# A change to a kernel

A Trainium2 kernel in raw Bass. Each change is traced through the code before it is run; then its result is given, and at the end why.

## The inputs

The reference program's inputs, by name, type and shape:

~~~text
L0_attn_x: float32 [4, 512, 128]
L0_attn_ln_g: float32 [128]
L0_attn_ln_b: float32 [128]
L0_attn_mh_g: float32 [8, 64]
L0_attn_mh_b: float32 [8, 64]
L0_attn_W_up_l: float32 [256, 128]
L0_attn_b_up_l: float32 [256]
L0_attn_W_up_r: float32 [512, 128]
L0_attn_b_up_r: float32 [512]
L0_attn_W_down: float32 [128, 512]
L0_attn_b_down: float32 [128]
L0_attn_conv_w: float32 [4]
L0_attn_conv_b: float32 []
L0_attn_W_skip: float32 [512, 256]
L0_attn_b_skip: float32 [512]
L0_attn_W_i: float32 [8, 256]
L0_attn_b_i: float32 [8]
L0_attn_W_f: float32 [8, 256]
L0_attn_b_f: float32 [8]
L0_attn_W_o: float32 [512, 256]
L0_attn_b_o: float32 [512]
L0_attn_W_q: float32 [512, 256]
L0_attn_b_q: float32 [512]
L0_attn_W_k: float32 [512, 256]
L0_attn_b_k: float32 [512]
L0_attn_W_v: float32 [512, 256]
L0_attn_b_v: float32 [512]
L0_ffn_w_router: float32 [128, 8]
L0_ffn_w1: float32 [8, 128, 512]
L0_ffn_b1: float32 [8, 512]
L0_ffn_w2: float32 [8, 512, 128]
L0_ffn_b2: float32 [8, 128]
~~~

## The kernel

This version passes the check below. Parts that the changes do not touch are left out, as marked.

~~~python
import math
from contextlib import ExitStack
import concourse.bass as bass
from concourse import mybir
F32 = mybir.dt.float32
F32R = mybir.dt.float32r
BF16 = mybir.dt.bfloat16
I32 = mybir.dt.int32
U32 = mybir.dt.uint32
ALU = mybir.AluOpType
ACT = mybir.ActivationFunctionType
AX_X = mybir.AxisListType.X
P = 128
D = 128
NT = 16
NB = 4
NC = 4
S = NC * P
NE = 8
F = 512
# ... lines 21 to 27 stand in the diff
HID = H * HD
NP_ = H // 2
CAP = 15.0
NEG = -1.0e30
CONST = {}
# ... lines 33 to 46 left out
class Steps:
    def __init__(self, eng, sem):
        self.eng, self.sem, self.base, self.n = eng, sem, 0, 0
    def did(self, ins):
        ins.then_inc(self.sem, 1)
        self.n += 1
    def do(self, ins):
        self.did(ins)
        self.eng.wait_ge(self.sem, self.base + self.n)
    def settle(self):
        self.eng.wait_ge(self.sem, self.base + self.n)
    def loop(self, i, per):
        self.before = self.base + self.n
        self.base, self.n, self.per = self.before + i * per, 0, per
    def looped(self, count):
        assert self.n == self.per, (self.n, self.per)
        self.base, self.n = self.before + count * self.per, 0
def macaron(nc, x, consts, colpack, rowpack, w_router, w1, w2, b2, wul, wult, wurt, wqt, wkt, wskt, wvt, wot,
# ... lines 65 to 72 stand in the diff
        def sem(name):
            return ctx.enter_context(nc.semaphore(name))
        bank = [ctx.enter_context(nc.psum_tensor(f"bank{i}", [P, 512], F32)) for i in range(8)]
        with ExitStack() as first:
            def whole(name, shape):
                return first.enter_context(nc.sbuf_tensor(name, shape, F32))
            W2 = whole("W2", [P, NE, FC, D])
            BROWS = whole("BROWS", [P, 4 * HID])
            WQT, WKT, WSKT = (whole(name, [P, 2, HID]) for name in ("WQT", "WKT", "WSKT"))
            whole("UNDER_WVL", [P, 2 * HID])
            WURT = whole("WURT", [P, HID])
            WCT = whole("WCT", [P, 256])
            whole("UNDER_XTL", [P, 512])
# ... lines 86 to 92 stand in the diff
        WQL, WKL, WSKL = (sb(name, [P, 2, HID], F32R) for name in ("WQL", "WKL", "WSKL"))
        WVL, WOL, WURL = (sb(name, [P, HID], F32R) for name in ("WVL", "WOL", "WURL"))
        WCL = sb("WCL", [P, 256], F32R)
        XTL, XCL = sb("XTL", [P, 512], F32R), sb("XCL", [P, 2, 512], F32R)
        X = sb("X", [P, NT, D])
# ... lines 98 to 100 left out
        W1 = sb("W1", [P, NE, W1C])
        B2 = sb("B2", [P, NE, D])
        WR, WRC = sb("WR", [P, NE]), sb("WRC", [P, NE])
        TZ = sb("TZ", [P, D])
        FOLD = sb("FOLD", [P, 2, D])
# ... lines 106 to 110 left out
        WDT = sb("WDT", [P, FC, D])
# ... lines 112 to 123 left out
            if name in BROW:
                return BROWS[:, BROW[name]:BROW[name] + w]
            return ROWS[:, ROW[name]:ROW[name] + w]
# ... lines 127 to 133 stand in the diff
        LNA = sb("LNA", [P, 8, NT])
        EX = sb("EX", [P, NT, NE])
        OH = sb("OH", [P, NT, NE])
        RT = sb("RT", [P, 8, NT])
        TOTE = sb("TOTE", [P, NE, NT])
        INCL = sb("INCL", [P, NE, NT])
        RK = sb("RK", [P, NT, NE])
        CMP = sb("CMP", [P, NE, NT])
        EB = sb("EB", [P, 8, NE])
        BE = sb("BE", [P, 24, NE])
        EIDF = sb("EIDF", [P, 24])
# ... lines 145 to 159 stand in the diff
        SA = sb("SA", [P, 4, 6])
        LA = sb("LA", [P, 12, 4])
        YH = XNT[:, 0:2, :]
# ... lines 163 to 189 left out
        xn_flat = XN0[:, :, :].rearrange("p t w -> p (t w)")
# ... lines 191 to 202 left out
        OUT = sb("OUT", [P, HID])
        B2R = OUT[:, :].rearrange("p (j d) -> p j d", j=RING)
        OUTT = sb("OUTT", [P, FC, P])
        CREDIT = sb("CREDIT", [1, 13])
# ... lines 207 to 213 stand in the diff
        fill_made, out_stored = sem("fill_made"), sem("out_stored")
        slots_filled = [sem(f"slots_filled_{f}") for f in range(2)]
        dve_step, pool_step = sem("dve_step"), sem("pool_step")
        def per_ffn(name):
            return [sem(f"{name}_{f}") for f in range(2)]
        def per_ffn_ring(name, n=RING):
            return [[sem(f"{name}_{f}_{i}") for i in range(n)] for f in range(2)]
        var_ready, rstd_ready, xn_ready = per_ffn("var_ready"), per_ffn("rstd_ready"), per_ffn("xn_ready")
        shift_ready = per_ffn("shift_ready")
        xt_full, xt_copied, logits_full = per_ffn("xt_full"), per_ffn("xt_copied"), per_ffn("logits_full")
        shifted, exp_ready, onehot_ready = per_ffn("shifted"), per_ffn("exp_ready"), per_ffn("onehot_ready")
        ranks_full, pos_ready, scattered = per_ffn("ranks_full"), per_ffn("pos_ready"), per_ffn("scattered")
        eid_ready, xb_loaded = per_ffn("eid_ready"), per_ffn_ring("xb_loaded")
        xbt_full, xbt_copied, w1_copied = per_ffn("xbt_full"), per_ffn("xbt_copied"), per_ffn("w1_copied")
# ... lines 228 to 234 stand in the diff
        w2_loaded, w_high, w_low = sem("w2_loaded"), sem("w_high"), sem("w_low")
        xt_high, xc_high, xc_low = sem("xt_high"), sem("xc_high"), sem("xc_low")
        a_var, a_rstd, z_ready, u_ready = sem("a_var"), sem("a_rstd"), sem("z_ready"), sem("u_ready")
        ubd_ready = sem("ubd_ready")
        pj_full, pj_free = sem("pj_full"), [sem(f"pj_free_{i}") for i in range(2)]
        tr_full, tr_free = sem("tr_full"), sem("tr_free")
        tanh_ready, xc_ready, rows_ready = sem("tanh_ready"), sem("xc_ready"), sem("rows_ready")
        rth_ready, m3_ready = sem("rth_ready"), sem("m3_ready")
        dm_full, dm_free, st_full, pt_ready = sem("dm_full"), sem("dm_free"), sem("st_full"), sem("pt_ready")
        hv_full, hv_read, cs_ready, qs_ready = sem("hv_full"), sem("hv_read"), sem("cs_ready"), sem("qs_ready")
        cen_ready, sq_ready, hvar_ready = sem("cen_ready"), sem("sq_ready"), sem("hvar_ready")
        hn_ready, outg_ready = sem("hn_ready"), sem("outg_ready")
        PJ = bank[0:2]
        TR, DM = bank[2], bank[3]
        SB = bank[4:6]
        NB_ = bank[6:8]
# ... lines 251 to 253 left out
        TR_USES = ["k0", "k1", "u0", "k2", "u1", "o0", "d0", "k3", "u2", "o1", "d1", "o2", "d2", "o3", "d3"]
# ... lines 255 to 269 left out
        def tr_read_at(b, use):
            return tr_free, tr_at(b, use) + 1
        def tr_full_at(b, use):
            return tr_full, tr_at(b, use)
        block = ctx.enter_context(nc.Block())
        def over_blocks(eng, turn):
            for j in range(RING):
                turn(j, j, 0)
            with eng.Fori(1, NBLK // RING) as n:
                for j in range(RING):
                    turn(RING * n + j, j, n)
            for j in range(NBLK % RING):
                turn(NBLK // RING * RING + j, j, NBLK // RING)
        GROUPS = [[(0, NT // 2), (NT // 2, NT)], [(0, NT - 4), (NT - 4, NT)]]
        TAIL = NBLK // RING * RING
        @block.sync
        def _(sp):
# ... lines 287 to 293 stand in the diff
            sp.dma_start(K[:, FIRST:], consts[:, FIRST:KEPT]).then_inc(consts_loaded, 16)
            sp.dma_start(W1[:, :, :], w1).then_inc(ffn_loaded, 16)
            sp.dma_start(W2[:, :, :, :], w2).then_inc(ffn_loaded, 16)
            sp.dma_start(B2[:, :, :], b2.partition_broadcast(P)).then_inc(ffn_loaded, 16)
            sp.dma_start(slots[1].rearrange("(k p) w -> p k w", p=P), FILL).then_inc(slots_filled[1], 16)
            for f in range(2):
# ... lines 300 to 307 stand in the diff
                    sp.wait_ge(xbt_full[f], k + 1)
                    sp.wait_ge(idx_copied[f], k + 1)
                    load_block(k + RING, j)
                sp.wait_ge(scattered[f], 16 * NT)
                for j in range(RING):
                    load_block(j, j)
                with sp.Fori(0, TAIL // RING - 1) as n:
                    for j in range(RING):
                        turn(RING * n + j, j, n)
                for k in range(TAIL - RING, NBLK):
                    turn(k, k % RING, k // RING)
                for j in range(RING):
# ... lines 320 to 331 stand in the diff
            g = nc.gpsimd
            step = Steps(pool, pool_step)
            step.did(g.memset(MHALF[:, :], -0.5))
            def count(at, pattern, base, per_partition):
                n = math.prod(num for _, num in pattern)
                return g.iota(IO[:, at:at + n], pattern, base=base, channel_multiplier=per_partition,
# ... lines 338 to 345 left out
            step.did(g.memset(FILL, 0.0))
            step.settle()
            def rstd(f, group):
                lo, hi = GROUPS[f][group]
                pool.wait_ge(var_ready[f], group + 1)
                g.tensor_tensor(LNA[:, 5, lo:hi], LNA[:, 4, lo:hi], MHALF[:, lo:hi], ALU.pow).then_inc(rstd_ready[f], 1)
            def token_numbers(f):
                step.do(g.tensor_copy(XN[f][:, :, D], const("token")))
            def ffn(f):
                if f == 0:
                    pool.wait_ge(first_loaded, 32)
                    g.tensor_copy(FILL[:, :, D], const("fill")).then_inc(fill_made, 1)
                    rstd(0, 0)
                rstd(f, 1)
                if f == 0:
                    g.memset(ZB[:, :, :], 1.0)
                    g.memset(VX[:, :, :, :], 1.0).then_inc(cleared, 1)
# ... lines 363 to 378 stand in the diff
                                ALU.pow).then_inc(a_rstd, 1)
            def add_bdown(b):
                pool.wait_ge(u_ready, b + 1)
                g.tensor_tensor(UB[:, :, :], UB[:, :, :],
                                row("bdown", D).unsqueeze(1).to_broadcast([P, 4, D]), ALU.add).then_inc(ubd_ready, 1)
# ... lines 384 to 409 left out
            with pool.Fori(0, NB - 1) as b:
                step.loop(b, 3 * NC)
                sequence(b, False)
            step.looped(NB - 1)
            sequence(NB - 1, True)
            ffn(1)
        @block.scalar
        def _(act):
# ... lines 418 to 425 left out
            def xn_channels(f, q):
                act.wait_ge(xt_full[f], q + 1)
                a.activation(XNT[:, q, :], bank[q % 2][:, :], ACT.Copy).then_inc(xt_copied[f], 1)
            def layer_norm(f, group):
                act.wait_ge(shift_ready[f], group + 1)
                for t in range(*GROUPS[f][group]):
                    a.activation(XN[f][:, t, 0:D], X[:, t, :], ACT.Identity, scale=LNA[:, 5, t:t + 1],
                                 bias=LNA[:, 6, t:t + 1]).then_inc(xn_ready[f], 1)
            def ffn(f):
                for q in range(3 * f, 4):
                    xn_channels(f, q)
                if f == 0:
# ... lines 438 to 444 stand in the diff
                    a.activation(MASKB[:, :], const("mask"), ACT.Copy)
                    act.wait_ge(picks_ready, 1)
                    a.activation(SELQ[:, :, :].rearrange("p c (h s) -> p (c h) s", h=H),
# ... lines 448 to 450 left out
                    a.activation(WCH[:, :], bank[5][:, 0:256], ACT.Copy).then_inc(w_high, 1)
                    act.wait_ge(fold_full, 4)
                    act.wait_ge(skip_bias_ready, 1)
                    for high, i in ((WURH, 6), (WVH, 7), (WOH, 4)):
                        a.activation(high[:, :], bank[i][:, :], ACT.Copy).then_inc(w_high, 1)
                def x_block(k, j):
                    act.wait_ge(xbt_full[f], k + 1)
                    a.activation(XBT[:, j % 2, :], bank[j % 2][:, 0:P], ACT.Copy).then_inc(xbt_copied[f], 1)
                def relu(k, j):
                    act.wait_ge(h_full[f], 2 * k + 1)
                    for c in range(2):
                        ins = a.activation(HT[:, j % 2, c, :], bank[2 + j % 2][:, c * P:(c + 1) * P], ACT.Relu,
                                           bias=W1R[:, j % 2, F + c:F + c + 1])
                    ins.then_inc(relu_act[f], 1)
                def turn(k, j, n):
                    if not (isinstance(k, int) and k + 2 >= NBLK):
                        x_block(k + 2, (j + 2) % RING)
                    if not (isinstance(k, int) and k + 1 >= NBLK):
                        relu(k + 1, (j + 1) % RING)
# ... lines 470 to 476 left out
            def head_silu(b):
                act.wait_ge(xc_ready, b + 1)
                for j in range(2):
                    act.wait_ge(*pj_full_at(b, f"x{j}"))
                    i = pj_bank(f"x{j}")
                    a.activation(YH[:, j, :], PJ[i][:, :], ACT.Identity, scale=0.5, bias=HBX[:, j:j + 1])\
# ... lines 483 to 489 left out
            def head_gates(b):
                act.wait_ge(*pj_full_at(b, "gates"))
                i = pj_bank("gates")
                a.activation(TIF[:, 1, :], PJ[i][:, P:2 * P], ACT.Tanh, scale=1.0 / CAP, bias=BIF[:, 1:2])
                a.activation(TIF[:, 0, :], PJ[i][:, 0:P], ACT.Tanh, scale=1.0 / CAP, bias=BIF[:, 0:1])\
                 .then_inc(pj_free[i], 1)
            def head_qk(b, m):
# ... lines 497 to 499 left out
                a.activation(QKT[:, m, :], PJ[i][:, :], ACT.Identity, bias=col("bq", m)).then_inc(pj_free[i], 1)
            def head_columns(b):
# ... lines 502 to 505 left out
                a.activation(EW[:, :, :], cols[:, 1, :, 0:H], ACT.Exp)
                a.activation(MINB[:, :, :], per_chunk[:, 1], ACT.Copy)
                a.activation(DEC[:, :, :], per_chunk[:, 0], ACT.Exp).then_inc(dm_free, 1)
                act.wait_ge(*dm_read_at(b, "columns"))
            def take(b, c, what):
# ... lines 511 to 515 left out
                elif what == "o":
                    a.activation(OT[:, c % 2, :], PJ[i][:, :], ACT.Tanh, scale=0.5).then_inc(pj_free[i], 1)
                elif what == "r":
                    a.activation(RTH[:, :], PJ[i][:, :], ACT.Tanh, scale=0.5).then_inc(rth_ready, 1)
                else:
                    a.activation(SK[c], PJ[i][:, :], ACT.Copy).then_inc(pj_free[i], 1)
            def decays(b, c, hf):
# ... lines 523 to 525 left out
                for m in range(4):
                    h = 2 * m + hf
                    ins = a.activation(DT[:, hf, m, :], DM[:, m * P:(m + 1) * P], ACT.Exp, bias=AC[:, c, h:h + 1])
                ins.then_inc(dm_free, 1)
            def state_decays(b, c):
# ... lines 531 to 533 left out
                for m in range(4):
                    ins = a.activation(E1[:, m, :], DM[:, m * P:(m + 1) * P], ACT.Exp, bias=MINB[:, c, m:m + 1])
# ... lines 536 to 539 left out
            def out_t(b, c):
                act.wait_ge(*tr_full_at(b, f"o{c}"))
                a.activation(OUTT[:, :, :].rearrange("p m t -> p (m t)"), TR[:, :], ACT.Copy, scale=0.5)\
# ... lines 543 to 591 left out
            def split_weights():
                act.wait_ge(y_full[0], NBLK)
                act.wait_ge(attn_consts, 1)
                act.wait_ge(attn_loaded, 64)
                for high, weights, scale in ((WQH, WQT, 1.0), (WKH, WKT, HD ** -0.5), (WSKH, WSKT, 1.0)):
                    a.activation(high[:, :, :], weights[:, :, :], ACT.Copy, scale=scale).then_inc(w_high, 1)
# ... lines 598 to 611 left out
            with act.Fori(0, NB - 1) as b:
                sequence(b, False)
            sequence(NB - 1, True)
            ffn(1)
        @block.tensor
        def _(pe):
# ... lines 618 to 624 left out
            def xn_channels(f, q):
                if f == 0:
                    pe.wait_ge(x_loaded[q], 16)
                else:
                    pe.wait_ge(*tr_read_at(NB - 1 if q == 3 else NB - 2, "d3"))
                if q >= 2:
                    pe.wait_ge(xt_copied[f], q - 1)
                elif f == 1:
                    pe.wait_ge(*pj_read_at(NB - 1, PJ_USES[NPJ - 2 + q]))
                for j in range(4):
                    ins = t_.transpose(bank[q % 2][:, j * P:(j + 1) * P], X[:, 4 * q + j, :], ident)
                ins.then_inc(xt_full[f], 1)
            def logits(f, q):
                pe.wait_ge(xt_copied[f], q + 1)
                if f == 1:
                    pe.wait_ge(*dm_read_at(NB - 1, DM_USES[-1]))
                else:
                    pe.wait_ge(router_ready, 1)
                for t in range(4 * q, 4 * q + 4):
                    ins = mm(bank[3][:, t * NE:(t + 1) * NE], XNT[:, q, t % 4 * P:(t % 4 + 1) * P], WRC[:, :])
                ins.then_inc(logits_full[f], 1)
            def ffn(f):
                if f == 0:
                    pe.wait_ge(first_loaded, 32)
                    mm(bank[3][:, 2 * P:2 * P + NE], const("ones"), WR[:, :]).then_inc(router_sum, 1)
                for q in range(3 * f, 4):
                    xn_channels(f, q)
                    if q > 3 * f:
                        logits(f, q - 1)
                logits(f, 3)
                pe.wait_ge(onehot_ready[f], 1)
                oh = OH[:, :, :].rearrange("p t e -> p (t e)")
                mm(bank[2][:, 0:P], const("tri"), oh)
                mm(bank[2][:, P:2 * P], const("ones"), oh).then_inc(ranks_full[f], 1)
                if f == 0:
# ... lines 660 to 662 left out
                    for j in range(2):
                        ins = mm(bank[4][:, j * D:(j + 1) * D], WULT[:, 3 + j * P:3 + (j + 1) * P], TZ[:, :])
                    ins.then_inc(fold_full, 1)
                    pe.wait_ge(folds_ready, 2)
                    mm(bank[5][:, 0:256], TZ[:, :], WCT[:, :])
                    mm(bank[6][:, :], TZ[:, :], WURT[:, :], True, False)
                    mm(bank[6][:, :], ident[0:1, :], row("br", HID)[0:1, :], False, True).then_inc(fold_full, 1)
                    pe.wait_ge(folds_ready, 3)
                    for i, w, bias in ((7, WVT, "bv"), (4, WOT, "bo")):
                        for j in range(2):
                            mm(bank[i][:, :], FOLD[:, j, :], w[:, j, :], j == 0, False)
                        mm(bank[i][:, :], ident[0:1, :], row(bias, HID)[0:1, :], False, True).then_inc(fold_full, 1)
                    pe.wait_ge(bif_scaled, 1)
                    for i in range(2):
                        ins = mm(bank[3 - i][:, 2 * P:2 * P + 1], HEADS[32 * i:32 * i + H, :], col("bif", 0, 32 * i, 32 * i + H))
# ... lines 678 to 684 left out
                def turn_x(k, j, n):
                    pe.wait_ge(xb_loaded[f][j], 16 * (n + 1))
                    t_.transpose(bank[j % 2][:, 0:P], XB[:, j, 0:D], ident).then_inc(xbt_full[f], 1)
                def up(k, j):
                    pe.wait_ge(xbt_copied[f], k + 1)
                    pe.wait_ge(w1_copied[f], k + 1)
                    for c in range(FC):
                        ins = mm(bank[2 + j % 2 + 2 * (c // 2)][:, (c % 2) * P:(c % 2 + 1) * P],
# ... lines 693 to 695 left out
                def down(k, j, e):
                    pe.wait_ge(relu_act[f], k + 1)
                    pe.wait_ge(relu_dve[f], k + 1)
                    if not (isinstance(k, int) and k < 2):
                        pe.wait_ge(y_ready[f], k - 1)
                    for c in range(FC):
                        ins = mm(bank[6 + j % 2][:, 0:D], HT[:, j % 2, c, :], W2[:, e, c, :], c == 0, c == FC - 1)
                    ins.then_inc(y_full[f], 1)
                def turn(k, j, n):
                    e = pe.value_load(EID[0:1, bass.ds(k, 1)], min_val=0, max_val=NE - 1)
                    if not (isinstance(k, int) and k + 2 >= NBLK):
                        turn_x(k + 2, (j + 2) % RING, n + (j + 2) // RING)
                    if not (isinstance(k, int) and k + 1 >= NBLK):
                        up(k + 1, (j + 1) % RING)
# ... lines 710 to 730 left out
            def head_x(b):
                pe.wait_ge(*pj_read_at(b, "z"))
                for j in range(2):
                    at = slice(j * P, (j + 1) * P)
                    mm3(pj_wait(b, f"x{j}")[:, :], (WCH[:, at], WCL[:, at]), (XTH[:, :], XTL[:, :]))\
# ... lines 736 to 749 left out
            def head_qk(b, high, low, name, between=None):
                if name == "q":
                    pe.wait_ge(xc_low, b + 1)
                for m in range(4):
# ... lines 754 to 756 left out
                    for j in range(2):
                        at = slice(m * P, (m + 1) * P)
                        ins = mm3(dst[:, :], (high[:, j, at], low[:, j, at]), (XCH[:, j, :], XCL[:, j, :]),
# ... lines 760 to 773 left out
            def project(b, c, what):
                at = slice(c * P, (c + 1) * P)
                if what == "s":
                    parts = [((XCH[:, j, at], XCL[:, j, at]), (WSKH[:, j, :], WSKL[:, j, :])) for j in range(2)]
                else:
                    high, low = {"v": (WVH, WVL), "o": (WOH, WOL), "r": (WURH, WURL)}[what]
                    parts = [((XTH[:, at], XTL[:, at]), (high[:, :], low[:, :]))]
# ... lines 781 to 809 left out
            def from_state(b, c):
# ... lines 811 to 813 left out
                else:
                    pe.wait_ge(*tr_read_at(b, f"u{c - 1}"))
# ... lines 816 to 821 left out
            def to_state(b, c):
                pe.wait_ge(*pj_read_at(b, f"v{c}"))
                pe.wait_ge(*tr_read_at(b, f"k{c}"))
# ... lines 825 to 843 left out
            def down_out(b, c):
                dst = tr_wait(b, f"d{c}")
                for m in range(4):
                    ins = mm(dst[:, 0:D], OUTT[:, m, :], WDT[:, m, :], m == 0, m == 3)
                ins.then_inc(tr_full, 1)
            def chunk(b, c, last):
# ... lines 850 to 886 left out
                if last and c == 3:
                    for q in range(3):
                        logits(1, q)
# ... lines 890 to 923 left out
            with pe.Fori(0, NB - 1) as b:
                sequence(b, False)
            sequence(NB - 1, True)
            ffn(1)
        @block.vector
        def _(dve):
# ... lines 930 to 932 left out
            def bc(ap, shape):
                return ap.unsqueeze(len(ap.shape)).to_broadcast(shape)
            def moments(st, w, n):
                did(v.tensor_tensor(w[:, 0, :], st[:, :, 1], st[:, :, 4], ALU.add))
                did(v.tensor_tensor(w[:, 1, :], st[:, :, 1], st[:, :, 4], ALU.subtract))
                do(v.tensor_tensor(w[:, 2, :], st[:, :, 2], st[:, :, 5], ALU.add))
                did(v.tensor_scalar(w[:, 0, :], w[:, 0, :], 0.5, None, ALU.mult))
                do(v.scalar_tensor_tensor(out=w[:, 1, :], in0=w[:, 1, :], scalar=0.25, in1=w[:, 1, :],
# ... lines 941 to 952 stand in the diff
                    if f == 0 and t % 4 == 0:
                        dve.wait_ge(x_loaded[t // 4], 16)
                    did(v.bn_stats(ST[:, t, :], X[:, t, :]))
                step.settle()
                moments(ST[:, lo:hi, :], LNA[:, :, lo:hi], D)
                v.tensor_scalar(LNA[:, 4, lo:hi], LNA[:, 3, lo:hi], 1e-5, None, ALU.add).then_inc(var_ready[f], 1)
            def router():
                dve.wait_ge(router_sum, 1)
                v.scalar_tensor_tensor(out=WRC[:, :], in0=bank[3][:, 2 * P:2 * P + NE], scalar=-1.0 / D, in1=WR[:, :],
                                       op0=ALU.mult, op1=ALU.add).then_inc(router_ready, 1)
            def shift(f, group):
                lo, hi = GROUPS[f][group]
                dve.wait_ge(rstd_ready[f], group + 1)
                v.scalar_tensor_tensor(out=LNA[:, 6, lo:hi], in0=LNA[:, 0, lo:hi], scalar=-1.0, in1=LNA[:, 5, lo:hi],
                                       op0=ALU.mult, op1=ALU.mult).then_inc(shift_ready[f], 1)
            def ffn(f):
# ... lines 969 to 971 left out
                    layer_moments(0, 0)
                layer_moments(f, 1)
                if f == 0:
# ... lines 975 to 988 stand in the diff
                                        TOTE[:, :, :].rearrange("p e t -> p (e t)"), 0.0, ALU.mult, ALU.add))
                do(v.tensor_tensor(CMP[:, :, :], bc(INCL[:, :, NT - 1], [P, NE, NT]),
                                   const("thr").unsqueeze(1).to_broadcast([P, NE, NT]), ALU.is_gt))
                did(v.tensor_tensor(INCL[:, :, :], INCL[:, :, :], TOTE[:, :, :], ALU.subtract))
                do(v.tensor_reduce(EB[:, 0, :], CMP[:, :, :], AX_X, ALU.add))
                do(v.tensor_tensor_scan(EB[:, 1, :], const("ones")[:, 0:NE], EB[:, 0, :], 0.0, ALU.mult, ALU.add))
                do(v.tensor_tensor(EB[:, 2, :], EB[:, 1, :], EB[:, 0, :], ALU.subtract))
                do(v.scalar_tensor_tensor(out=INCL[:, :, :], in0=bc(EB[:, 2, :], [P, NE, NT]), scalar=float(P),
                                          in1=INCL[:, :, :], op0=ALU.mult, op1=ALU.add))
                do(v.tensor_tensor(RK[:, :, :], bank[2][:, 0:P].rearrange("p (t e) -> p t e", e=NE),
                                   INCL[:, :, :].rearrange("p e t -> p t e"), ALU.add))
# ... lines 1000 to 1017 stand in the diff
                if f == 0:
                    attn_setup()
                dve.wait_ge(ffn_loaded, 48)
                def copy_idx(k, j):
# ... lines 1022 to 1027 stand in the diff
                    if not (isinstance(k, int) and k < 2):
                        dve.wait_ge(relu_act[f], k - 1)
                        dve.wait_ge(relu_dve[f], k - 1)
                    v.tensor_copy(B2R[:, j, :], B2[:, e, :])
                    v.tensor_copy(W1R[:, j % 2, :], W1[:, e, :]).then_inc(w1_copied[f], 1)
                def relu(k, j):
                    dve.wait_ge(h_full[f], 2 * k + 2)
                    for c in range(2):
                        ins = v.tensor_scalar(HT[:, j % 2, 2 + c, :], bank[4 + j % 2][:, c * P:(c + 1) * P],
                                              W1R[:, j % 2, F + 2 + c:F + 3 + c], 0.0, ALU.add, ALU.max)
# ... lines 1038 to 1044 stand in the diff
                    if within(1):
                        relu(k + 1, (j + 1) % RING)
                        copy_idx(k + 1, (j + 1) % RING)
                    if within(3):
                        copy_w1(k + 3, (j + 3) % RING)
                    add_b2(k, j)
                copy_w1(0, 0)
                copy_w1(1, 1)
                copy_idx(0, 0)
                relu(0, 0)
                copy_w1(2, 2)
# ... lines 1056 to 1069 stand in the diff
                dve.wait_ge(counted, 1)
                do(v.tensor_scalar(WHERE[:, 0:3], IO[:, 1:4], 0.0, None, ALU.is_ge))
                do(v.tensor_reduce(where(4), WHERE[:, 0:3], AX_X, ALU.add))
                do(v.scalar_tensor_tensor(out=where(5), in0=where(4), scalar=-float(Q), in1=IO[:, 0:1],
                                          op0=ALU.mult, op1=ALU.add))
                do(v.tensor_scalar(WHERE[:, 6:9], IO[:, 4:7], where(5), None, ALU.is_le))
                do(v.tensor_reduce(where(9), WHERE[:, 6:9], AX_X, ALU.add))
# ... lines 1077 to 1079 left out
                do(v.tensor_reduce(where(11), WHERE[:, 12:15], AX_X, ALU.add))
# ... lines 1081 to 1100 left out
                did(v.tensor_tensor(rowm, rowm, bc(CMASK[:, :], [P, NC, NP_]), ALU.mult))
                did(v.tensor_scalar(DECLQ[:, :].rearrange("p (o e) -> p o e", o=2),
                                    bc(IO[:, 16:18], [P, 2, HD]), where(15), None, ALU.is_equal))
                step.settle()
            def attn_setup():
# ... lines 1106 to 1118 left out
                do(v.tensor_copy(FOLD[:, :, :].rearrange("p j c -> p (j c)"), bank[4][:, 0:2 * D]))
# ... lines 1120 to 1124 left out
                do(v.tensor_reduce(HBX[:, :], BSH[:, :, :], AX_X, ALU.add))
# ... lines 1126 to 1137 left out
                do(v.tensor_tensor(SK23[0:1, 0, :], SK23[0:1, 0, :], SKIPB[0:1, :].bitcast(F32), ALU.subtract))
# ... lines 1139 to 1141 left out
                for i in range(2):
                    did(v.tensor_copy(BIF[:, i:i + 1], bank[3 - i][:, 2 * P:2 * P + 1]))
                dve.wait_ge(w_high, 1)
                did(v.tensor_tensor(WCL[:, :], bank[5][:, 0:256], WCH[:, :].bitcast(F32), ALU.subtract))
                for n, (low, high, i) in enumerate(((WURL, WURH, 6), (WVL, WVH, 7), (WOL, WOH, 4))):
                    dve.wait_ge(w_high, n + 2)
                    did(v.tensor_tensor(low[:, :], bank[i][:, :], high[:, :].bitcast(F32), ALU.subtract))
# ... lines 1149 to 1156 left out
            def norm_moments(b):
                for j in range(4):
                    did(v.bn_stats(SA[:, j, :], X[:, bass.ds(b * 4 + j, 1), :].rearrange("p a d -> p (a d)")))
                step.settle()
                moments(SA, LA, D)
                v.tensor_scalar(LA[:, 5, :], LA[:, 3, :], 1.0 + 1e-6, 1e-11, ALU.mult, ALU.add)
                v.tensor_scalar(LA[:, 4, :], LA[:, 3, :], 1e-5, None, ALU.add).then_inc(a_var, 1)
                xs = X[:, bass.ds(b * 4, 4), :]
                do(v.tensor_tensor(UB[:, :, :], xs, bc(LA[:, 0, :], [P, 4, D]), ALU.subtract))
            def scale_norm(b):
                dve.wait_ge(a_rstd, b + 1)
                v.tensor_tensor(ZB[:, :, 1:], UB[:, :, 1:], bc(LA[:, 7, :], [P, 4, D - 1]), ALU.mult).then_inc(z_ready, 1)
                dve.wait_ge(z_ready, b + 1)
                v.tensor_tensor(UB[:, :, :], UB[:, :, :], bc(LA[:, 6, :], [P, 4, D]), ALU.mult).then_inc(u_ready, 1)
            def add_u(b):
                xs = X[:, bass.ds(b * 4, 4), :]
                dve.wait_ge(ubd_ready, b + 1)
                do(v.tensor_tensor(xs, xs, UB[:, :, :], ALU.add))
            def low_weights():
                dve.wait_ge(w_high, 5)
                did(v.tensor_tensor(WQL[:, :, :], WQT[:, :, :], WQH[:, :, :].bitcast(F32), ALU.subtract))
                dve.wait_ge(w_high, 6)
                did(v.scalar_tensor_tensor(out=WKL[:, :, :], in0=WKT[:, :, :], scalar=HD ** -0.5,
                                           in1=WKH[:, :, :].bitcast(F32), op0=ALU.mult, op1=ALU.subtract))
                dve.wait_ge(w_high, 7)
                did(v.tensor_tensor(WSKL[:, :, :], WSKT[:, :, :], WSKH[:, :, :].bitcast(F32), ALU.subtract))
                step.settle()
                v.memset(CREDIT[:, 0:1], 0.0).then_inc(w_low, 1)
            def low_xt(b):
                dve.wait_ge(xt_high, b + 1)
                v.tensor_tensor(XTL[:, :], PJ[0][:, :], XTH[:, :].bitcast(F32), ALU.subtract).then_inc(pj_free[0], 1)
            def low_xc(b):
                dve.wait_ge(xc_high, b + 1)
                dve.wait_ge(*pj_full_at(b, "gates"))
                v.tensor_tensor(XCL[:, :, :], XC[:, :, :], XCH[:, :, :].bitcast(F32), ALU.subtract).then_inc(xc_low, 1)
# ... lines 1192 to 1198 left out
            def gate_scans(b):
# ... lines 1200 to 1202 left out
                do(v.scalar_tensor_tensor(out=AG[:, 0, :], in0=TIF[:, 0, :], scalar=CAP, in1=FL[:, 0, :],
                                          op0=ALU.mult, op1=ALU.subtract))
                do(v.tensor_tensor_scan(FL[:, 1, :], AG[:, 0, :], AG[:, 0, :], NEG, ALU.max, ALU.max))
                v.tensor_tensor(ENDS[:, :, :], bc(FL[:, :, P - 1], [P, 2, NC]),
                                CMASK[:, :].unsqueeze(1).to_broadcast([P, 2, NC]), ALU.mult).then_inc(carry_ready, 1)
            def gate_rows(b):
# ... lines 1209 to 1213 left out
                do(v.tensor_reduce(PAIR[:, 1:2], MINC[:, :], AX_X, ALU.add))
                do(v.tensor_scalar(MM[:, :], FL[:, 1, :], PAIR[:, 1:2], None, ALU.max))
                did(v.tensor_copy(MHI[:, :], MM[:, :]))
                did(v.tensor_scalar(AG[:, 1, :], AG[:, 0, :], MM[:, P - 1:P], None, ALU.subtract))
                did(v.tensor_tensor(PAIR[:, 0:1], PAIR[:, 1:2], MM[:, P - 1:P], ALU.subtract))
                step.settle()
                v.tensor_tensor(GM[:, :, :], bc(PAIR[:, :], [P, 2, NC * NP_]),
# ... lines 1221 to 1227 left out
            def take_k(b, c):
# ... lines 1229 to 1231 left out
                v.tensor_tensor(KW[:, c % 2, :, :], TR[:, :].rearrange("p (h d) -> p h d", h=H),
                                bc(EW[:, c, :], [P, H, HD]), ALU.mult).then_inc(tr_free, 1)
# ... lines 1234 to 1248 left out
            def new_state(b, c):
# ... lines 1250 to 1252 left out
                do(v.tensor_tensor(CS[:, :, :], CS[:, :, :], bc(DEC[:, c, :], [P, NP_, HD + 1]), ALU.mult))
                v.tensor_tensor(CS[:, :, :], CS[:, :, :], TR[:, 0:260].rearrange("p (m d) -> p m d", m=4),
                                ALU.add).then_inc(tr_free, 1)
                dve.wait_ge(*tr_read_at(b, f"u{c}"))
            def centre(b, c):
# ... lines 1258 to 1264 left out
                do(v.reciprocal(DN[:, 1, :, :], DN[:, 0, :, :]))
                did(v.tensor_tensor(h2[:, 0], sums[0][:, :, 0:HD], bc(DN[:, 1, 0, :], [P, NP_, HD]), ALU.mult))
                step.settle()
                v.tensor_tensor(h2[:, 1], sums[1][:, :, 0:HD], bc(DN[:, 1, 1, :], [P, NP_, HD]), ALU.mult)\
# ... lines 1269 to 1274 left out
                do(v.tensor_reduce(HS[:, 0, :], H2[:, :, :], AX_X, ALU.add))
                do(v.tensor_scalar(HS[:, 0, :], HS[:, 0, :], 1.0 / HD, None, ALU.mult))
                v.tensor_tensor(H2[:, :, :], H2[:, :, :], bc(HS[:, 0, :], [P, H, HD]), ALU.subtract)\
                 .then_inc(cen_ready, 1)
            def variance(b, c):
                dve.wait_ge(sq_ready, b * NC + c + 1)
                do(v.tensor_reduce(HS[:, 1, :], SQ[:, :, :], AX_X, ALU.add))
# ... lines 1282 to 1289 left out
            def update_x(b, c):
                dve.wait_ge(*tr_full_at(b, f"d{c}"))
                t = X[:, bass.ds(b * 4 + c, 1), :].rearrange("p a d -> p (a d)")
                v.tensor_tensor(t, t, TR[:, 0:D], ALU.add).then_inc(tr_free, 1)
            def chunk(b, c, last):
# ... lines 1295 to 1315 left out
                if last and c == 2:
                    shift(1, 0)
# ... lines 1318 to 1353 left out
            with dve.Fori(0, NB - 1) as b:
                step.loop(b, PER)
                sequence(b, False)
            step.looped(NB - 1)
            sequence(NB - 1, True)
            dve.wait_ge(*tr_read_at(NB - 1, "d3"))
            ffn(1)
def _shape_constants(np):
    k = np.zeros((P, NCONST), np.float32)
    def put(name, a):
        at, w = CONST[name]
        k[:a.shape[0], at:at + w] = a
# ... lines 1366 to 1370 left out
    for part in range(3):
        k[32 * part:32 * part + H, CONST["sel"][0]:CONST["sel"][0] + H * P] = -np.repeat(np.eye(H), P, axis=1)
    put("decl", (np.arange(H)[:, None] % 2) == (np.arange(P)[None, :] >= HD))
    put("decr", (np.arange(H)[:, None] // 2) == np.arange(NP_)[None, :])
    put("rev", np.tile(NE - np.arange(NE), (P, 1)))
    put("thr", np.tile(P * np.arange(NT), (P, 1)))
    put("fill", NT * P + P * np.arange(NBLK)[None, :] + p)
    put("token", P * np.arange(NT)[None, :] + p)
    put("blk", np.tile(np.arange(24), (P, 1)))
    put("reset", np.tile(np.arange(S) % P != 0, (P, 1)))
    put("reset16", np.tile(np.arange(NE * NT) % NT != 0, (P, 1)))
    return k
def kernel(**inputs):
# ... lines 1384 to 1404 left out
    w1 = np.concatenate([a["f_w1"].transpose(1, 0, 2), a["f_b1"].reshape(NE, FC, P).transpose(2, 0, 1)], axis=2)
    arrays = {
        "x": a["x"].reshape(NT * P, D), "consts": _shape_constants(np), "colpack": cols, "rowpack": rows,
        "w_router": a["f_w_router"], "w1": w1, "w2": a["f_w2"].reshape(NE, FC, P, D).transpose(2, 0, 1, 3),
        "b2": a["f_b2"], "wul": a["W_up_l"].reshape(2, P, D).transpose(1, 0, 2),
        "wult": np.concatenate([np.zeros((P, 3), np.float32), a["W_up_l"].T], axis=1), "wurt": a["W_up_r"].T,
# ... lines 1411 to 1415 left out
    for name, v in arrays.items():
        arrays[name] = v = np.ascontiguousarray(v)
        args.append(nc.dram_tensor(name, v.shape, _mybir.dt.from_np(v.dtype), kind="ExternalInput").ap())
    args.append(nc.dram_tensor("out", (NT * P, D), F32, kind="ExternalOutput").ap())
# ... lines 1420 to 1422 left out
~~~

## The check

Each version is built for the chip and then run in the instruction-level simulator with its race detector on. The run must end, and the outputs must be finite and agree with the reference within bounds. A version can fail by a data race, a semaphore race, a deadlock, NaN or inf, wrong values, a read of memory that it has not written, or a refusal by the build. The simulator fills memory that was never written with NaN and refuses most reads of bytes that still belong to an earlier tile.

## Change 1, to the kernel above

~~~diff
--- before.py
+++ after.py
@@ -21,7 +21,7 @@
 FC = F // P
 NBLK = NT + NE - 1
 W1C = F + FC
-SLOT = D + 1
+SLOT = [D + 1, D + 2]
 RING = 4
 H = 8
 HD = 64
@@ -65,8 +65,8 @@
             wift, wdt, out):
     x_v = x.rearrange("(t p) d -> p t d", p=P)
     out_v = out.rearrange("(t p) d -> p t d", p=P)
-    slots = [nc.dram_tensor(f"slots_{f}", [NBLK * P, SLOT], F32, kind="Internal").ap() for f in range(2)]
-    by_token = [nc.dram_tensor(f"by_token_{f}", [NT * P + NBLK * P, D], F32, kind="Internal").ap() for f in range(2)]
+    slots = [nc.dram_tensor(f"slots_{f}", [NBLK * P, SLOT[f]], F32, kind="Internal").ap() for f in range(2)]
+    by_token = nc.dram_tensor("by_token", [NT * P + NBLK * P, D], F32, kind="Internal").ap()
     with ExitStack() as ctx:
         def sb(name, shape, dt=F32):
             return ctx.enter_context(nc.sbuf_tensor(name, shape, dt))
@@ -86,7 +86,7 @@
             XC = whole("XC", [P, 2, 512])
         with ExitStack() as second:
             second.enter_context(nc.sbuf_tensor("BEFORE_XN1", [P, NE * FC * D + 4 * HID], F32))
-            XN1 = second.enter_context(nc.sbuf_tensor("XN1", [P, NT, SLOT], F32))
+            XN1 = second.enter_context(nc.sbuf_tensor("XN1", [P, NT, SLOT[1]], F32))
         WQH, WKH, WSKH = (sb(name, [P, 2, HID], F32R) for name in ("WQH", "WKH", "WSKH"))
         XCH = sb("XCH", [P, 2, 512], F32R)
         WVH, WOH, WURH, XTH = (sb(name, [P, HID], F32R) for name in ("WVH", "WOH", "WURH", "XTH"))
@@ -127,7 +127,7 @@
         def col(name, i=0, lo=0, hi=P):
             return COLS[lo:hi, COL[name] + i:COL[name] + i + 1]
         ident = const("ident")
-        XN0 = sb("XN0", [P, NT, SLOT])
+        XN0 = sb("XN0", [P, NT, SLOT[0]])
         XN = [XN0, XN1]
         XNT = sb("XNT", [P, 4, 512])
         ST = sb("ST", [P, NT, 6])
@@ -145,15 +145,15 @@
         EID = sb("EID", [P, 24], I32)
         POS = sb("POS", [P, NT], U32)
         MHALF = sb("MHALF", [P, NT])
-        XB = sb("XB", [P, RING, SLOT])
-        IDX = sb("IDX", [P, RING], U32)
+        XB = sb("XB", [P, RING, SLOT[1]])
+        IDX, WT = sb("IDX", [P, RING], U32), sb("WT", [P, RING])
         XBT = sb("XBT", [P, 2, P])
         W1R = sb("W1R", [P, 2, W1C])
         HT = sb("HT", [P, 2, FC, P])
         YB = sb("YB", [P, RING, D])
         QKT = sb("QKT", [P, 8, 512])
         QT, KT = QKT[:, 0:4, :], QKT[:, 4:8, :]
-        FILL = QKT[:, :, :].rearrange("p a n -> p (a n)")[:, 0:NBLK * SLOT].rearrange("p (k w) -> p k w", w=SLOT)
+        FILL = QKT[:, :, :].rearrange("p a n -> p (a n)")[:, 0:NBLK * SLOT[1]].rearrange("p (k w) -> p k w", w=SLOT[1])
         YG = QT.rearrange("p a (t d) -> p (a t) d", d=D)
         ZB = sb("ZB", [P, 4, D])
         UB = sb("UB", [P, 4, D])
@@ -207,7 +207,7 @@
         x_loaded = [sem(f"x_loaded_{q}") for q in range(4)]
         first_loaded, consts_loaded, cols_loaded = sem("first_loaded"), sem("consts_loaded"), sem("cols_loaded")
         ffn_loaded, folds_loaded, attn_loaded = sem("ffn_loaded"), sem("folds_loaded"), sem("attn_loaded")
-        router_sum, router_ready = sem("router_sum"), sem("router_ready")
+        router_sum, router_ready, weights_ready = sem("router_sum"), sem("router_ready"), sem("weights_ready")
         cleared, constants_cast = sem("cleared"), sem("constants_cast")
         counted, picks_ready = sem("counted"), sem("picks_ready")
         bif_scaled, bif_full, carry_ready = sem("bif_scaled"), sem("bif_full"), sem("carry_ready")
@@ -228,7 +228,8 @@
         idx_copied = per_ffn("idx_copied")
         h_full, relu_act, relu_dve = per_ffn("h_full"), per_ffn("relu_act"), per_ffn("relu_dve")
         y_full, y_ready, y_sent = per_ffn("y_full"), per_ffn("y_ready"), per_ffn_ring("y_sent")
-        y_loaded, ffn_done = per_ffn_ring("y_loaded"), per_ffn("ffn_done")
+        y_summed = sem("y_summed")
+        y_loaded, ffn_done = [sem(f"y_loaded_{q}") for q in range(4)], sem("ffn_done")
         folds_ready, fold_full, folds_split = sem("folds_ready"), sem("fold_full"), sem("folds_split")
         skip_bias_ready = sem("skip_bias_ready")
         attn_consts = sem("attn_consts")
@@ -287,7 +288,7 @@
             for q in range(4):
                 sp.dma_start(X[:, 4 * q:4 * q + 4, :], x_v[:, 4 * q:4 * q + 4, :]).then_inc(x_loaded[q], 16)
             sp.wait_ge(fill_made, 1)
-            sp.dma_start(slots[0].rearrange("(k p) w -> p k w", p=P), FILL).then_inc(slots_filled[0], 16)
+            sp.dma_start(slots[0].rearrange("(k p) w -> p k w", p=P), FILL[:, :, 0:SLOT[0]]).then_inc(slots_filled[0], 16)
             sp.dma_start(COLS[:, :], colpack).then_inc(cols_loaded, 16)
             sp.dma_start(BROWS[0:1, :], rowpack[0:NBROW].unsqueeze(0)).then_inc(cols_loaded, 16)
             sp.dma_start(ROWS[:, :], rowpack[NBROW:NBROW + NROW].partition_broadcast(P)).then_inc(cols_loaded, 16)
@@ -300,8 +301,11 @@
                 if f == 1:
                     sp.wait_ge(pj_full, NB * NPJ)
                     sp.dma_start(W2[:, :, :, :], w2).then_inc(w2_loaded, 16)
+                    for q in range(4):
+                        sp.wait_ge(*tr_read_at(NB - 1 if q == 3 else NB - 2, "d3"))
+                        sp.dma_start(out_v[:, 4 * q:4 * q + 4, :], X[:, 4 * q:4 * q + 4, :]).then_inc(out_stored, 16)
                 def load_block(k, j):
-                    sp.dma_start(XB[:, j, :], slots[f][bass.ds(k * P, P), :]).then_inc(xb_loaded[f][j], 16)
+                    sp.dma_start(XB[:, j, 0:SLOT[f]], slots[f][bass.ds(k * P, P), :]).then_inc(xb_loaded[f][j], 16)
                 def turn(k, j, n):
                     if isinstance(k, int) and k + RING >= NBLK:
                         return
@@ -320,12 +324,9 @@
                     sp.wait_ge(y_sent[f][j], 16 * len(range(j, NBLK, RING)))
                 if f == 0:
                     sp.wait_ge(slots_filled[1], 16)
-                for q in range(4):
-                    sp.dma_start(YG[:, 4 * q:4 * q + 4, :], by_token[f][512 * q:512 * (q + 1), :]
-                                 .rearrange("(t p) d -> p t d", p=P)).then_inc(y_loaded[f][q], 16)
-            for g in range(4):
-                sp.wait_ge(ffn_done[1], 4 * g + 4)
-                sp.dma_start(out_v[:, 4 * g:4 * g + 4, :], X[:, 4 * g:4 * g + 4, :]).then_inc(out_stored, 16)
+                    for q in range(4):
+                        sp.dma_start(YG[:, 4 * q:4 * q + 4, :], by_token[512 * q:512 * (q + 1), :]
+                                     .rearrange("(t p) d -> p t d", p=P)).then_inc(y_loaded[q], 16)
             sp.wait_ge(out_stored, 64)
         @block.gpsimd
         def _(pool):
@@ -363,16 +364,25 @@
                 token_numbers(f)
                 pool.wait_ge(slots_filled[f], 16)
                 pool.wait_ge(pos_ready[f], 1)
+                if f == 1:
+                    pool.wait_ge(weights_ready, 1)
                 pool.wait_ge(xn_ready[f], NT)
                 for t in range(NT):
                     g.indirect_dma_start(out=slots[f], out_offset=bass.IndirectOffsetOnAxis(ap=POS[:, t:t + 1], axis=0),
                                          in_=XN[f][:, t, :], in_offset=None).then_inc(scattered[f], 16)
+                if f == 1:
+                    pool.wait_ge(out_stored, 64)
                 for k in range(NBLK):
                     j = k % RING
                     pool.wait_ge(y_ready[f], k + 1)
-                    g.indirect_dma_start(out=by_token[f],
-                                         out_offset=bass.IndirectOffsetOnAxis(ap=IDX[:, j:j + 1], axis=0),
-                                         in_=YB[:, j, :], in_offset=None).then_inc(y_sent[f][j], 16)
+                    at = bass.IndirectOffsetOnAxis(ap=IDX[:, j:j + 1], axis=0)
+                    if f == 0:
+                        g.indirect_dma_start(out=by_token, out_offset=at, in_=YB[:, j, :], in_offset=None)\
+                            .then_inc(y_sent[f][j], 16)
+                    else:
+                        g.indirect_dma_start(out=out, out_offset=at, in_=YB[:, j, :], in_offset=None,
+                                             bounds_check=NT * P - 1, oob_is_err=False, compute_op=ALU.add)\
+                            .then_inc(y_sent[f][j], 16)
             def norms(b):
                 pool.wait_ge(a_var, b + 1)
                 g.tensor_tensor(LA[:, 6:8, :], LA[:, 4:6, :], MHALF[:, 0:8].rearrange("p (i j) -> p i j", i=2),
@@ -438,7 +448,12 @@
                     layer_norm(0, 0)
                 layer_norm(f, 1)
                 act.wait_ge(shifted[f], 1)
-                a.activation(EX[:, :, :], EX[:, :, :], ACT.Exp).then_inc(exp_ready[f], 1)
+                if f == 0:
+                    a.activation(EX[:, :, :], EX[:, :, :], ACT.Exp).then_inc(exp_ready[f], 1)
+                else:
+                    for t in range(NT):
+                        a.activation(EX[:, t, :], bank[3][:, t * NE:(t + 1) * NE], ACT.Exp, scale=LNA[:, 5, t:t + 1],
+                                     bias=LNA[:, 7, t:t + 1], accum_out=RT[:, 2, t:t + 1]).then_inc(exp_ready[f], 1)
                 if f == 0:
                     act.wait_ge(consts_loaded, 16)
                     a.activation(IDB[:, :], ident, ACT.Copy)
@@ -941,12 +956,12 @@
                                           op0=ALU.mult, op1=ALU.mult))
                 do(v.scalar_tensor_tensor(out=w[:, 3, :], in0=w[:, 2, :], scalar=1.0 / n, in1=w[:, 1, :],
                                           op0=ALU.mult, op1=ALU.add))
-            def combine(f, q):
-                dve.wait_ge(y_loaded[f][q], 16)
+            def combine(q):
+                dve.wait_ge(y_loaded[q], 16)
                 for t in range(4 * q, 4 * q + 4):
                     v.scalar_tensor_tensor(out=X[:, t, :], in0=YG[:, t, :], scalar=RT[:, 3, t:t + 1],
-                                           in1=X[:, t, :], op0=ALU.mult, op1=ALU.add).then_inc(ffn_done[f], 1)
-                dve.wait_ge(ffn_done[f], 4 * q + 4)
+                                           in1=X[:, t, :], op0=ALU.mult, op1=ALU.add).then_inc(ffn_done, 1)
+                dve.wait_ge(ffn_done, 4 * q + 4)
             def layer_moments(f, group):
                 lo, hi = GROUPS[f][group]
                 for t in range(lo, hi):
@@ -975,14 +990,20 @@
                     shift(0, 0)
                 dve.wait_ge(logits_full[f], 4)
                 logits = bank[3][:, 0:NT * NE].rearrange("p (t e) -> p t e", e=NE)
+                if f == 1:
+                    shift(f, 1)
                 do(v.tensor_reduce(RT[:, 0, :], logits, AX_X, ALU.max))
+                if f == 1:
+                    v.scalar_tensor_tensor(out=LNA[:, 7, :], in0=RT[:, 0, :], scalar=-1.0, in1=LNA[:, 5, :],
+                                           op0=ALU.mult, op1=ALU.mult).then_inc(shifted[f], 1)
                 do(v.tensor_tensor(OH[:, :, :], logits, bc(RT[:, 0, :], [P, NT, NE]), ALU.is_equal))
                 rev = const("rev").unsqueeze(1).to_broadcast([P, NT, NE])
                 do(v.tensor_tensor(OH[:, :, :], OH[:, :, :], rev, ALU.mult))
                 do(v.tensor_reduce(RT[:, 1, :], OH[:, :, :], AX_X, ALU.max))
                 v.tensor_tensor(OH[:, :, :], rev, bc(RT[:, 1, :], [P, NT, NE]), ALU.is_equal)\
                     .then_inc(onehot_ready[f], 1)
-                shift(f, 1)
+                if f == 0:
+                    shift(f, 1)
                 dve.wait_ge(ranks_full[f], 1)
                 do(v.tensor_copy(TOTE[:, :, :], bank[2][:, P:2 * P].rearrange("p (t e) -> p e t", e=NE)))
                 do(v.tensor_tensor_scan(INCL[:, :, :].rearrange("p e t -> p (e t)"), const("reset16"),
@@ -1000,18 +1021,24 @@
                 do(v.tensor_tensor(RK[:, :, :], RK[:, :, :], OH[:, :, :], ALU.mult))
                 do(v.tensor_reduce(RT[:, 4, :], RK[:, :, :], AX_X, ALU.add))
                 v.tensor_copy(POS[:, :], RT[:, 4, :]).then_inc(pos_ready[f], 1)
-                do(v.tensor_tensor(EX[:, :, :], logits, bc(RT[:, 0, :], [P, NT, NE]), ALU.subtract))
-                v.tensor_tensor(EX[:, :, :], EX[:, :, :], bc(LNA[:, 5, :], [P, NT, NE]), ALU.mult)\
-                    .then_inc(shifted[f], 1)
-                if f == 0:
+                if f == 0:
+                    do(v.tensor_tensor(EX[:, :, :], logits, bc(RT[:, 0, :], [P, NT, NE]), ALU.subtract))
+                    v.tensor_tensor(EX[:, :, :], EX[:, :, :], bc(LNA[:, 5, :], [P, NT, NE]), ALU.mult)\
+                        .then_inc(shifted[f], 1)
                     gate_masks()
-                dve.wait_ge(exp_ready[f], 1)
-                did(v.tensor_reduce(RT[:, 2, :], EX[:, :, :], AX_X, ALU.add))
+                    dve.wait_ge(exp_ready[f], 1)
+                    did(v.tensor_reduce(RT[:, 2, :], EX[:, :, :], AX_X, ALU.add))
+                else:
+                    dve.wait_ge(exp_ready[f], NT)
+                    do(v.reciprocal(RT[:, 3, :], RT[:, 2, :]))
+                    v.tensor_scalar(XN1[:, :, D + 1], RT[:, 3, :], 0.5, None, ALU.mult).then_inc(weights_ready, 1)
                 do(v.tensor_tensor(BE[:, :, :], bc(const("blk"), [P, 24, NE]),
                                    EB[:, 1, :].unsqueeze(1).to_broadcast([P, 24, NE]), ALU.is_ge))
-                did(v.reciprocal(RT[:, 3, :], RT[:, 2, :]))
+                if f == 0:
+                    did(v.reciprocal(RT[:, 3, :], RT[:, 2, :]))
                 do(v.tensor_reduce(EIDF[:, :], BE[:, :, :], AX_X, ALU.add))
-                did(v.tensor_scalar(RT[:, 3, :], RT[:, 3, :], 0.5, None, ALU.mult))
+                if f == 0:
+                    did(v.tensor_scalar(RT[:, 3, :], RT[:, 3, :], 0.5, None, ALU.mult))
                 do(v.tensor_scalar(EIDF[:, :], EIDF[:, :], float(NE - 1), None, ALU.min))
                 v.tensor_copy(EID[:, :], EIDF[:, :]).then_inc(eid_ready[f], 1)
                 dve.wait_ge(eid_ready[f], 1)
@@ -1022,6 +1049,8 @@
                     dve.wait_ge(xbt_full[f], k + 1)
                     if not (isinstance(k, int) and k < RING):
                         dve.wait_ge(y_sent[f][j], 4 * (k - j))
+                    if f == 1:
+                        did(v.tensor_copy(WT[:, j:j + 1], XB[:, j, D + 1:D + 2]))
                     v.tensor_copy(IDX[:, j:j + 1], XB[:, j, D:D + 1]).then_inc(idx_copied[f], 1)
                 def copy_w1(k, j):
                     e = dve.value_load(EID[0:1, bass.ds(k, 1)], min_val=0, max_val=NE - 1)
@@ -1038,7 +1067,15 @@
                     ins.then_inc(relu_dve[f], 1)
                 def add_b2(k, j):
                     dve.wait_ge(y_full[f], k + 1)
-                    v.tensor_tensor(YB[:, j, :], bank[6 + j % 2][:, 0:D], B2R[:, j, :], ALU.add).then_inc(y_ready[f], 1)
+                    if f == 0:
+                        v.tensor_tensor(YB[:, j, :], bank[6 + j % 2][:, 0:D], B2R[:, j, :], ALU.add)\
+                            .then_inc(y_ready[f], 1)
+                    else:
+                        v.tensor_tensor(YB[:, j, :], bank[6 + j % 2][:, 0:D], B2R[:, j, :], ALU.add)\
+                            .then_inc(y_summed, 1)
+                        dve.wait_ge(y_summed, k + 1)
+                        v.tensor_scalar(YB[:, j, :], YB[:, j, :], WT[:, j:j + 1], None, ALU.mult)\
+                            .then_inc(y_ready[f], 1)
                 def turn(k, j, n):
                     def within(i):
                         return not (isinstance(k, int) and k + i >= NBLK)
@@ -1056,14 +1093,13 @@
                 over_blocks(dve, turn)
                 if f == 0:
                     low_weights()
-                combine(f, 0)
-                if f == 0:
+                    combine(0)
                     norm_moments(0)
                     scale_norm(0)
-                    combine(0, 1)
+                    combine(1)
                     low_xt(0)
-                for q in range(2 - f, 4):
-                    combine(f, q)
+                    for q in range(2, 4):
+                        combine(q)
             def gate_masks():
                 def where(i):
                     return WHERE[:, i:i + 1]
~~~

### Trace

1. Inventory, in the diff's order.
- `SLOT = [D + 1, D + 2]`: 129 columns for f=0, 130 for f=1. This touches `slots`, `XN0`, `XN1`, `XB` and `FILL`. `by_token` becomes one DRAM tensor.
- `WT` [P,4] is new. Semaphores `weights_ready` and `y_summed` are new. `y_loaded` and `ffn_done` lose their f index.
- SP: `slots[0]` is filled from `FILL[:, :, 0:SLOT[0]]`. For f=1 the four stores of X to `out_v` move before the block loads. `YG` loads happen for f=0 only.
- Pool: f=1 waits `weights_ready` and `out_stored`, then scatters with `compute_op=ALU.add` into `out`.
- ACT: f=1 takes 16 Exps straight from `bank[3]`, with `accum_out` into `RT[:, 2, t]`.
- DVE: `combine` is f=0 only. For f=1, `shift(f, 1)` moves earlier, `LNA[:, 7, :]` is written, and the weight goes to `XN1[:, :, D + 1]`. `copy_idx` also fills `WT`, and `add_b2` gains a multiply.

2. Does the wider `XN1` reach something live? BEFORE_XN1 is 4096+2048 = 6144 floats, so `XN1` takes [6144, 8224). That covers WQL and WKL (2048 floats) and 32 floats of WSKL. Only t=15 crosses into WSKL, at columns 98..129. `layer_norm(1, 0)` covers t<12 and ends by 11*130+128 = 1558, inside WKL. Tile 15 is written in `ffn(1)`: by ACT after shift_ready 2, by Pool after `rstd(1, 1)`, and by DVE after `dve.wait_ge(*tr_read_at(NB - 1, "d3"))`. The extra 16 floats are written in the same phase as before. The last projections stand partly in unseen lines, but chunk 3's output d3 needs its skip term.

3. Does `FILL` fit and hold data? 23*130 = 2990 floats against 4096 in `QKT`. `g.memset(FILL, 0.0)` covers column 129 and is settled before `fill_made`, and both fill DMAs follow `fill_made`. `sp.wait_ge(slots_filled[1], 16)` still precedes the YG loads into the same bytes. Padding slots therefore carry weight 0 and token 2048+128k+p.

4. Are the early X stores ordered after the last update of X? q=0..2 wait for d3 of block 2, and q=3 waits for d3 of block 3. `update_x` increments `tr_free` itself, and `add_u` is done and waited on the same engine. After that, X is only read in ffn(1), since combine for f=1 is gone. Nothing in sequence 3 waits for an SP action placed after these stores, so no cycle appears.

5. Does accumulation start on complete data? `pool.wait_ge(out_stored, 64)` needs all four DMAs at 16 each. The Trainium skill's DMA page says the full increment means the data landed, so 64 is sound. SP reaches the stores before waiting for `scattered[1]`, so Pool cannot block them.

6. Is the accumulate legal, and can it lose additions? The skill's DMA page restricts accumulation to GpSimd's queue and warns about repeated indices and about other accesses to the same bytes. Each token has one slot, so indices inside a DMA and across the 23 DMAs are distinct. Padding indices start at 2048, above `bounds_check=NT * P - 1`, and `oob_is_err=False` applies. SP's final waits on `y_sent[1][j]` cover completion. A detector that took the whole of `out` for each scatter could object; the printed lines do not settle that, while the actual rows are disjoint.

7. Does the f=1 router chain close?
- DVE waits logits_full 4, then `shift(1, 1)` waits rstd_ready 2. Pool gives that after var_ready 2, which comes earlier on DVE.
- The maximum is taken with `do`, and LNA7 = -max*rstd increments `shifted`. Row 7 of `LNA` [P,8,NT] exists, and moments use rows 0..3.
- ACT first runs four layer norms, then waits `shifted`, then 16 Exps give exp(rstd*l - rstd*max), the former value. `accum_out` gives the sums.
- `dve.wait_ge(exp_ready[f], NT)` waits for 16 increments. The reciprocal is done with `do`, and times 0.5 it goes to column 129.
- Pool waits `weights_ready` before its scatter. No cycle.

8. Who else touches `bank[3]` during the Exps? DVE increments `shifted` and then issues `OH = (logits is_equal max)`, another read of bank 3. ACT may read bank 3 once `shifted` fires, and no wait orders that pair. The skill's PSUM page says a ScalarE read against a VectorE read of one bank and quadrant collides on the chip. Both are reads, so no data race exists in the plain sense. By duration, ACT has four layer norms between shift_ready 2 and the Exps, about 0.3 to 0.4 us each. DVE has one reduce, one small op and the 128-element compare, about 0.7 us in all. Actual overlap is unlikely, but happens-before order is missing. This stays open as a real hazard on the chip and a possible refusal by the check.

9. Can PE overwrite bank 3 before the Exps finish? `up(1)` writes bank 3 and waits `xbt_copied[1]` at 2, which ACT gives after its Exps in FIFO order. That write is ordered.

10. Is `WT` ordered? `copy_idx(k)` uses `did`, and nothing waits on that step. `add_b2(k)` then increments `y_summed` from a later instruction on the same in-order engine and waits for k+1 before reading `WT`, so that wait covers the copy. First trip: WT[0] is copied before the loop, and y_summed 1 is awaited in add_b2(0). Middle, k=9: j=1, y_summed 10. Last, k=22: j=2, y_summed 23. For reuse, `copy_idx(9)` waits y_sent[1] at 4*(9-1) = 32, two scatters, and the latter follows y_ready of block 5, which is the multiply that read WT[1].

11. Does `did` inside `Fori` break the step count? The body is traced once with four copies but runs four times, so `dve_step` runs 12 ahead of the Python count. A later `do` or `settle` would then pass early. For f=1, after `over_blocks` there is no `low_weights`, no `norm_moments` and no combine, and inside the loop only `did` is used. `looped` was called before `ffn(1)`. The drift harms nothing.

12. Are XB and YB reuse sound? SP reloads XB after `idx_copied`, which is incremented after the WT copy. `y_ready` moves to the multiply, so Pool reads the finished YB, and PE's wait on y_ready k-1 for banks 6 and 7 only becomes later. `load_block` writes 129 columns for f=0 and 130 for f=1, and column 129 is read only for f=1.

13. Weighing. Values, counts and waits agree throughout. The riskiest new accesses are the accumulates into `out`, closed by `pool.wait_ge(out_stored, 64)` and unique tokens, and the unordered pair of reads of bank 3 in step 8, which no line closes. That pair is read against read and apparently separated in time, so a pass is the likelier forecast, with a bank conflict as the main alternative.

Verdict before the run: it passes the check (chance of passing: 62 in 100).

### Result

The version failed with a data race.

~~~text
PsumBankConflict: PSUM bank conflict (core 0): Activation READ(bank3) and the earlier DVE READ(bank3) both use PSUM bank 3, partitions 0-31, and nothing orders them: the earlier instruction is DVE instruction #785 and engine Activation is only synchronized with DVE instructions through #784.
Prior Instruction I-5230 : DVE TensorTensor out=[dt.float32@OH_set:[[128, 128], [1, 128]]] in=[dt.float32@bank3_set:[[512, 128], [1, 128]], dt.float32@RT_set:[[128, 128], [1, 16], [0, 8]]] op=AluOpType.is_equal  update:S[dve_step]++1
Current Instruction I-1325 : ACT Activation wait:S[shifted_1]>=1 out=[dt.float32@EX_set:[[128, 128], [1, 8]], dt.float32@RT_set+32:[[128, 128], [1, 1]]] in=[dt.float32@bank3_set:[[512, 128], [1, 8]], dt.float32@LNA_set+112:[[128, 128], [1, 1]], dt.float32@LNA_set+80:[[128, 128], [1, 1]], 0] func=ActivationFunctionType.Exp  update:S[exp_ready_1]++1
~~~

## Trying a fix

Step 8 found it: the compare into `OH` is DVE #785, I-5230; ACT's I-1325 waits only for `shifted_1` >= 1, which covers DVE through #784, the write of `LNA[:, 7, :]`. That increment must follow the compare's completion.

~~~diff
--- before.py
+++ after.py
@@ -994,8 +994,8 @@
                     shift(f, 1)
                 do(v.tensor_reduce(RT[:, 0, :], logits, AX_X, ALU.max))
+                do(v.tensor_tensor(OH[:, :, :], logits, bc(RT[:, 0, :], [P, NT, NE]), ALU.is_equal))
                 if f == 1:
                     v.scalar_tensor_tensor(out=LNA[:, 7, :], in0=RT[:, 0, :], scalar=-1.0, in1=LNA[:, 5, :],
                                            op0=ALU.mult, op1=ALU.mult).then_inc(shifted[f], 1)
-                do(v.tensor_tensor(OH[:, :, :], logits, bc(RT[:, 0, :], [P, NT, NE]), ALU.is_equal))
                 rev = const("rev").unsqueeze(1).to_broadcast([P, NT, NE])
                 do(v.tensor_tensor(OH[:, :, :], OH[:, :, :], rev, ALU.mult))
~~~

The compare's `do` waits for its completion before `LNA[:, 7, :]` is issued, so `shifted` orders both reads of bank 3 before the Exps. For f=1 DVE has no later read of `logits`, and PE's next write there follows `xbt_copied`. Step counts and operands stay the same, and no cycle is added. What remains at risk lies behind this fault: the accumulates into `out` and the new `WT` copies, neither yet reached by the check. Chance of passing: 77 in 100.

The patched version passed the check.

The run confirms that ordering the compare before the `shifted` increment removes the conflict; the patched version was not run on a chip. The patch cures the fault. It gives up only the freedom of the f=1 Exps to start during the compare. "That increment must follow the compare's completion" is too strong: an ACT wait on `onehot_ready[1]` would also order the pair. The `WT` copies and the accumulates passed unchanged.

## Why change 1 failed

The Trainium skill's PSUM page decides the case: ScalarE and VectorE reads of one bank and quadrant at once collide, giving error 1004 and mostly wrong data. Missing order alone does no harm on a chip; overlap does, and the four layer norms may make it rare. Before the change, `Exp` read `EX` in SBUF, and DVE's `EX` instructions had finished with the bank before `shifted` fired.

The trace in hindsight. Step 8 found the exact pair and wrote "no wait orders that pair"; step 13 then forecast a pass because the reads were "apparently separated in time". Its "Values, counts and waits agree throughout" is false, since the wait that step 8 looked for is missing. It assumed that estimated durations could stand for order, while the check looks for order and the printed place of the `shifted` increment ahead of the compare settled the case.

Step 10 closed `WT` on the `y_summed` wait, and step 11 found the step count's drift of 12 harmless. The patched version keeps both lines as they were and passes, so the simulator bears both out.

Step 6's doubt about the scatters into `out` is answered for the simulator too: the patched version keeps them and passes.

To carry over. When a change makes two engines access the same PSUM bank and quadrant, two reads included, check that waits order every such pair, one way or the other, so that the first access has completed before the second starts; estimated durations do not count as order.
